# A change to a kernel

A Trainium2 kernel in Tile. Each change is traced through the code before it is run; then its result is given, and at the end why.

## The inputs

The reference program's inputs, by name, type and shape:

~~~text
x: float32 [2, 256, 64, 64]
L0_conv_w_qkv: float32 [768, 256]
L0_conv_w_proj: float32 [256, 256]
L1_conv_g_w: float32 [256, 256]
L1_conv_g_b: float32 [256]
L1_conv_theta_w: float32 [64, 64]
L1_conv_theta_b: float32 [64]
L1_conv_phi_w: float32 [64, 192]
L1_conv_phi_b: float32 [64]
L1_conv_W_w: float32 [256, 256]
L1_conv_W_b: float32 [256]
L1_conv_bn_gamma: float32 [256]
L1_conv_bn_beta: float32 [256]
L1_conv_bn_mean: float32 [256]
L1_conv_bn_var: float32 [256]
~~~

## The kernel

This version passes the check below.

~~~python
import math
from contextlib import ExitStack
import concourse.bass as bass
import concourse.tile as tile
from concourse import mybir
from concourse._compat import with_exitstack
from concourse.masks import make_identity
F32 = mybir.dt.float32
BF16 = mybir.dt.bfloat16
AF = mybir.ActivationFunctionType
ALU = mybir.AluOpType
AX = mybir.AxisListType
B, C, HH, WW = 2, 256, 64, 64
N = HH * WW
HEADS, D = 8, 32
QH = 4
QUADS = HEADS // QH
CM = C // 4
M = N // 4
P = 128
NC = C // P
NB = 512
NI = N // NB
NJ = N // P
EPS = 1e-5
G_B, W_B, GAMMA, BETA, MEAN, VAR, THETA_B, PHI_B = 0, 2, 4, 6, 8, 10, 12, 13
NPAR = 14
@with_exitstack
def conv_attention(
    ctx: ExitStack,
    tc: tile.TileContext,
    x: bass.AP,
    wqk: bass.AP,
    wv: bass.AP,
    wproj: bass.AP,
    gw: bass.AP,
    ww: bass.AP,
    thetaw: bass.AP,
    phiw: bass.AP,
    params: bass.AP,
    out: bass.AP,
):
    nc = tc.nc
    scale = 1.0 / math.sqrt(D)
    ONES, TWOS = 6, 5
    const = ctx.enter_context(tc.tile_pool(name="const", bufs=1))
    big = ctx.enter_context(tc.tile_pool(name="big", bufs=1))
    xs = ctx.enter_context(tc.tile_pool(name="xs", bufs=1))
    qkv = ctx.enter_context(tc.tile_pool(name="qkv", bufs=2))
    work = ctx.enter_context(tc.tile_pool(name="work", bufs=2))
    probs = ctx.enter_context(tc.tile_pool(name="probs", bufs=1))
    ps_s = ctx.enter_context(tc.tile_pool(name="ps_s", bufs=2, space=bass.MemoryType.PSUM))
    spare = ctx.enter_context(
        tc.tile_pool(name="spare", bufs=2, space=bass.MemoryType.DRAM)
    )
    ps_m = ctx.enter_context(tc.tile_pool(name="ps_m", bufs=4, space=bass.MemoryType.PSUM))
    def scores(name):
        return ps_s.tile([P, 2, NB], F32, tag="s", name=name)
    def scratch(name):
        return ps_m.tile([P, NB], F32, tag="m", name=name)
    def single(name):
        return probs.tile([P, 2, NB], F32, tag="one", name=name, bufs=ONES)
    def double(name):
        return probs.tile([P, 2, 2, NB], F32, tag="two", name=name, bufs=TWOS)
    wqk_sb = const.tile([P, NC, QUADS, 2, P], F32, name="wqk_sb")
    wv_sb = const.tile([P, NC, C], F32, name="wv_sb")
    par = const.tile([P, NPAR], F32, name="par")
    def load_x(b, i, t):
        nc.sync.dma_start(
            out=t, in_=x[b].rearrange("(o p) n -> p o n", p=P)[:, :, bass.ts(i, NB)]
        )
        return t
    nc.scalar.dma_start(out=wqk_sb, in_=wqk.rearrange("(o p) a t m -> p o a t m", p=P))
    nc.scalar.dma_start(out=wv_sb, in_=wv.rearrange("(o p) m -> p o m", p=P))
    nc.scalar.dma_start(out=par, in_=params)
    def late_weights(b):
        t = xs.tile([P, NC, NB], F32, tag="x", name=f"weights_{b}")
        project_w = t[:, 0, :].rearrange("p (c m) -> p c m", c=NC)
        phi_w = t[:, 1, :C].rearrange("p (c m) -> p c m", c=NC)
        theta_w = t[:CM, 1, C : C + 2 * CM]
        nc.sync.dma_start(out=project_w, in_=wproj.rearrange("(o p) m -> p o m", p=P))
        nc.sync.dma_start(out=theta_w, in_=thetaw)
        nc.sync.dma_start(out=phi_w[CM:P, 0, :], in_=phiw[0 : P - CM, :])
        nc.sync.dma_start(out=phi_w[:, 1, :], in_=phiw[P - CM :, :])
        return project_w, theta_w, phi_w
    ident = work.tile([P, P], F32, tag="r", name="ident", bufs=1)
    make_identity(nc, ident)
    ident_b = const.tile([P, P], BF16, name="ident_b")
    nc.vector.tensor_copy(ident_b, ident)
    ones = const.tile([P, P], F32, name="ones")
    nc.gpsimd.memset(ones, 1.0)
    ones_b = const.tile([P, P], BF16, name="ones_b")
    nc.vector.tensor_copy(ones_b, ones)
    bn_scale = const.tile([P, NC], F32, name="bn_scale")
    bn_shift = const.tile([P, NC], F32, name="bn_shift")
    nc.vector.tensor_scalar_add(bn_scale, par[:, VAR : VAR + NC], EPS)
    nc.scalar.activation(bn_scale, bn_scale, AF.Sqrt)
    nc.scalar.activation(bn_shift, bn_scale, AF.Exp)
    nc.vector.reciprocal(bn_scale, bn_scale)
    nc.vector.tensor_mul(bn_scale, bn_scale, par[:, GAMMA : GAMMA + NC])
    nc.vector.tensor_sub(bn_shift, par[:, W_B : W_B + NC], par[:, MEAN : MEAN + NC])
    nc.vector.tensor_mul(bn_shift, bn_shift, bn_scale)
    nc.vector.tensor_add(bn_shift, bn_shift, par[:, BETA : BETA + NC])
    t = const.tile([P, NB // P, QH, D], BF16, name="terms")
    nc.gpsimd.memset(t, 0.0)
    def negate(name, neg):
        rest = work.tile([P, NB // P, QH], F32, tag="rest", name=f"rest_{name}")
        nc.gpsimd.tensor_copy(t[:, :, :, 0], neg)
        nc.gpsimd.tensor_sub(rest, neg, t[:, :, :, 0])
        nc.gpsimd.tensor_copy(t[:, :, :, 1], rest)
        nc.gpsimd.tensor_sub(rest, rest, t[:, :, :, 1])
        nc.gpsimd.tensor_copy(t[:, :, :, 2], rest)
        def rows():
            pt = scratch(f"pt_{name}")
            for j in range(NB // P):
                nc.tensor.matmul(
                    pt[:, bass.ts(j, P)],
                    t[:, j].rearrange("p h d -> p (h d)"),
                    ident_b,
                    start=True,
                    stop=True,
                )
            to = work.tile([P, NB], BF16, tag="rows", name=f"rows_{name}")
            nc.scalar.copy(to, pt)
            return to
        return rows
    QUAD = [(b, qd) for b in range(B) for qd in range(QUADS)]
    q, k, v, kd = {}, {}, {}, {}
    held = {}
    def make(what, n, i):
        b, qd = QUAD[n]
        if (b, i) not in held:
            name = f"x_{what}_{n}_{i}"
            held.clear()
            held[b, i] = load_x(b, i, xs.tile([P, NC, NB], F32, tag="x", name=name))
        xc = held[b, i]
        name = f"{what}_{b}_{qd}_{i}"
        pq = scratch(name)
        if what == "v":
            if i == 0:
                v[n] = qkv.tile([P, NJ, QH, D], F32, tag="v", name=f"v_{n}")
            for j in range(NB // P):
                for c in range(NC):
                    nc.tensor.matmul(
                        pq[:, bass.ts(j, P)],
                        xc[:, c, bass.ts(j, P)],
                        wv_sb[:, c, bass.ts(qd, P)],
                        start=(c == 0),
                        stop=(c == NC - 1),
                    )
                if j % 2 == 1:
                    yield
            nc.scalar.copy(v[n][:, bass.ts(i, NB // P)].rearrange("p j h d -> p (j h d)"), pq)
            return
        for c in range(NC):
            nc.tensor.matmul(
                pq,
                wqk_sb[:, c, qd, 0 if what == "q" else 1, :],
                xc[:, c, :],
                start=(c == 0),
                stop=(c == NC - 1),
            )
            yield
        if what == "q":
            to = q[n, i] = qkv.tile([P, NB], F32, tag="q", name=f"q_{n}_{i}", bufs=3)
        else:
            if i == 0:
                k[n] = qkv.tile([P, N], F32, tag="k", name=f"k_{n}")
            to = k[n][:, bass.ts(i, NB)]
        nc.scalar.copy(to, pq)
        if what == "k" and i % 2 == 0 and i > 0 and n == 0:
            between(n, i // 2 - 1)
        if what == "k" and i == NI - 1 and n == 0:
            rounds(n)
        if what == "k" and i % 2 == 1 and n == 0:
            if i == 1:
                kd[n] = qkv.tile([P, NI // 4, NB], F32, tag="kd", name=f"kd_{n}")
            differences(n, i // 2, (kd[n] if i < NI // 2 else last_kd)[:, i // 2 % (NI // 4), :])
        elif what == "k" and i == NI // 2 - 1:
            kd[n] = qkv.tile([P, NI // 4, NB], F32, tag="kd", name=f"kd_{n}")
            for c in range(2):
                differences(n, c, kd[n][:, c, :])
    last_kd = const.tile([P, NI // 4, NB], F32, name="last_kd")
    def differences(n, c, to):
        two = k[n][:, bass.ts(c, 2 * NB)]
        nc.gpsimd.tensor_sub(to, two[:, NB:], two[:, :NB])
    mid_kd = const.tile([P, NI // 2 - 1, NB], F32, name="mid_kd")
    turn_kd = const.tile([P, NB // P - 1, P], F32, name="turn_kd")
    def between(n, c):
        two = k[n][:, NB * (2 * c + 1) : NB * (2 * c + 3)]
        nc.gpsimd.tensor_sub(mid_kd[:, c, :], two[:, NB:], two[:, :NB])
    def rounds(n):
        nc.gpsimd.tensor_sub(
            turn_kd,
            k[n][:, P:NB].rearrange("p (a n) -> p a n", n=P),
            k[n][:, N - NB : N - P].rearrange("p (a n) -> p a n", n=P),
        )
    def renew(i, j, n):
        if (i, j) == (NI - 1, NJ - 6):
            between(n + 1, 0)
        elif (i, j) == (NI - 1, NJ - 4):
            between(n + 1, 1)
        elif (i, j) == (NI - 1, NJ - 2):
            differences(n + 1, 2, last_kd[:, 0, :])
            between(n + 1, 2)
        elif (i, j) == (0, 0):
            differences(n, 3, last_kd[:, 1, :])
        elif (i, j) == (0, 2):
            rounds(n)
    def during(n, i):
        if i < NI - 2:
            return [("q", n, i + 2), ("k", n + 1, i), ("v", n + 1, i)]
        if i == NI - 2:
            return [("k", n + 1, i), ("k", n + 1, i + 1), ("q", n + 1, 0)]
        return [("v", n + 1, i - 1), ("v", n + 1, i), ("q", n + 1, 1)]
    reduced, cut = None, None
    LEAST = -3.4028234663852886e38
    part = const.tile([P, NB // P, QH, NI], F32, name="part")
    nc.vector.memset(part, LEAST)
    def product(n, i, g, h, keys, ps=None):
        if ps is None:
            ps = scratch(f"ps_{n}_{i}_{g}_{h}")
        nc.tensor.matmul(
            ps,
            q[n, i][bass.ts(h, D), bass.ts(g, P)],
            keys[bass.ts(h, D), :],
            start=True,
            stop=True,
        )
        return ps
    def plain(n, i, g, h, j):
        nonlocal reduced
        ps = product(n, i, g, h, k[n][:, bass.ts(j, NB)])
        reduced = nc.vector.tensor_reduce(part[:, g, h, j : j + 1], ps, AX.X, ALU.max)
    def pair(n, i, g, h, jp):
        nonlocal cut
        ps = product(n, i, g, h, (kd[n] if jp < NI // 4 else last_kd)[:, jp % (NI // 4), :])
        over = work.tile([P, NB], F32, tag="over", name=f"over_{n}_{i}_{g}_{h}")
        cut = nc.scalar.activation(over, ps, AF.Relu)
        yield
        joint(product(n, i, g, h, k[n][:, bass.ts(2 * jp, NB)]), over, g, h, jp)
        yield
    def joint(ps, over, g, h, jp):
        nonlocal reduced
        reduced = nc.vector.tensor_tensor_reduce(
            out=ps,
            in0=ps,
            in1=over,
            scale=1.0,
            scalar=LEAST,
            op0=ALU.add,
            op1=ALU.max,
            accum_out=part[:, g, h, 2 * jp : 2 * jp + 1],
        )
    def first_block():
        order = [(jp, g) for jp in range(NI // 2) for g in range(NB // P)]
        over = {}
        for slot in range(2 * len(order) + 1):
            todo = []
            for two, at in ((0, slot), (2, slot - 1)):
                if not 0 <= at < 2 * len(order):
                    continue
                jp, g = order[at // 2]
                if two == 0 and at % 2 == 0:
                    t = double(f"over_{jp}_{g}")
                    over[at // 2] = t.rearrange("p a b n -> p (a b) n")
                s = scores(f"ps_{jp}_{g}_{at % 2}") if two else None
                if at % 2 == 0:
                    keys = (kd[0] if jp < NI // 4 else last_kd)[:, jp % (NI // 4), :]
                else:
                    keys = k[0][:, bass.ts(2 * jp, NB)]
                for h in (two, two + 1):
                    ps = product(0, 0, g, h, keys, s[:, h - 2, :] if two else None)
                    todo.append((ps, over[at // 2][:, h, :], g, h, jp, at % 2))
            for ps, o, g, h, jp, second in todo:
                if second:
                    joint(ps, o, g, h, jp)
                else:
                    nc.scalar.activation(o, ps, AF.Relu)
            yield
    G = NB // P
    def of_head(n, i, h):
        chunks = 0 if h < 2 else NI // 2 if i == 0 and n > 0 else NI
        pairs = [(g, jp) for jp in range(chunks // 2) for g in range(G)]
        plains = [(g, j) for g in range(G) for j in range(chunks, NI)]
        if h == 3:
            if not plains:
                g, jp = pairs.pop()
                plains = [(g, 2 * jp), (g, 2 * jp + 1)]
            plain(n, i, plains[0][0], h, plains[0][1])
            plains = plains[1:]
            yield
        for x in pairs:
            yield from pair(n, i, x[0], h, x[1])
        for x in plains:
            plain(n, i, x[0], h, x[1])
            yield
    def maxima(n, i):
        if (n, i) == (0, 0):
            yield from first_block()
        else:
            heads = [of_head(n, i, h) for h in range(QH)]
            for step in range(G * NI):
                for two in (0, 1), ((2, 3) if step % 2 == 0 else (3, 2)):
                    for h in two:
                        next(heads[h])
                    yield
        neg = work.tile([P, NB // P, QH], F32, tag="neg", name=f"neg_{n}_{i}")
        nc.vector.tensor_reduce(neg, part, AX.X, ALU.max, negate=True)
        rows.append(negate(f"{n}_{i}", neg))
        if i == 0 and n > 0:
            nc.vector.memset(part[:, :, 2:, :], LEAST)
    rows = []
    def all_maxima():
        for n in range(len(QUAD)):
            for i in range(NI):
                yield from maxima(n, i)
    maxes = all_maxima()
    def advance(steps, n=1):
        for _ in range(n):
            next(steps, None)
    seen = set()
    def make_rows():
        for i, r in enumerate(rows):
            if callable(r):
                if i in seen:
                    rows[i] = r()
                seen.add(i)
    def attend(b, y):
        class Block:
            def __init__(self, qd, i):
                self.n, self.qd, self.i = QUAD.index((b, qd)), qd, i
                self.name = f"{b}_{qd}_{i}"
                self.rows = self.n * NI + i
                self.num = y[:, qd, bass.ts(i, NB)]
                self.sums = {}
                self.last = []
        def keys(j):
            return j % NI * (NB // P) + j // NI
        def score(s, pair, blk, j):
            c, a = j % NI, j // NI
            if j == 0:
                kj = k[blk.n][:, :P]
            elif c == 0:
                kj = turn_kd[:, a - 1, :]
            else:
                made = mid_kd if c % 2 == 0 else kd[blk.n] if c < NI // 2 else last_kd
                at = c // 2 - 1 if c % 2 == 0 else c // 2 % 2
                kj = made[:, at, bass.ts(a, P)]
            for t in range(2):
                h = 2 * pair + t
                nc.tensor.matmul(
                    s[:, t, :],
                    kj[bass.ts(h, D), :],
                    q[blk.n, blk.i][bass.ts(h, D), :],
                    start=False,
                    stop=True,
                    skip_group_check=j > 0,
                )
        def subtract(s, pair, blk):
            for t in range(2):
                h = 2 * pair + t
                nc.tensor.matmul(
                    s[:, t, :],
                    ones_b[bass.ts(h, D), :],
                    rows[blk.rows][bass.ts(h, D), :],
                    start=True,
                    stop=False,
                )
        def weigh(blk, j, p):
            w = scratch(f"w_{blk.name}_{j}")
            for h in range(QH):
                nc.tensor.matmul(
                    w[bass.ts(h, D), :],
                    v[blk.n][:, keys(j), h, :],
                    p[h // 2][:, h % 2, :],
                    start=True,
                    stop=True,
                )
            if j == 0:
                nc.vector.tensor_copy(blk.num, w)
            else:
                nc.vector.tensor_add(blk.num, blk.num, w)
        added = None
        def add(blk, j, p, two):
            nonlocal added
            if j == 0:
                blk.sums[0] = p[0]
            elif j % 2 and (blk.n, blk.i) == (len(QUAD) - 1, NI - 1):
                if j == 1:
                    blk.last.append(p[0])
                else:
                    nc.vector.tensor_add(blk.last[0], blk.last[0], p[0])
            elif j < NJ - 1:
                added = nc.gpsimd.tensor_add(blk.sums[0], blk.sums[0], p[0])
            if j % 2:
                n = 1 + j // 2 % 2
                if j < 4:
                    blk.sums[n] = two
                else:
                    sent = nc.gpsimd.dma_start(out=blk.sums[n], in_=two, accum_op=ALU.add)
            if j == NJ - 1 and (blk.n, blk.i) != (len(QUAD) - 1, NI - 1):
                with tc.issue_after(sent.ins):
                    added = nc.gpsimd.tensor_add(blk.sums[0], blk.sums[0], p[0])
        def normalize(blk):
            theirs = [blk.sums[n][:, j] for j in range(2) for n in (1, 2)]
            if (blk.qd, blk.i) != (QUADS - 1, NI - 1):
                with tc.issue_after(added.ins):
                    nc.gpsimd.dma_start(out=blk.sums[1], in_=blk.sums[2], accum_op=ALU.add)
                yield
                theirs = [single(f"whole_{blk.name}")]
                with tc.issue_after(added.ins):
                    nc.gpsimd.tensor_add(theirs[0], blk.sums[1][:, 0], blk.sums[1][:, 1])
                yield
            den = scratch(f"den_{blk.name}")
            mine = [[blk.sums[0], *blk.last], theirs]
            for n in range(max(map(len, mine))):
                for h in range(QH):
                    those = mine[h // 2]
                    if n < len(those):
                        nc.tensor.matmul(
                            den[bass.ts(h, D), :],
                            ones[:, :D],
                            those[n][:, h % 2, :],
                            start=(n == 0),
                            stop=(n == len(those) - 1),
                        )
            r = work.tile([P, NB], F32, tag="r", name=f"r_{blk.name}", bufs=1)
            nc.scalar.copy(r, den)
            yield
            if (blk.qd, blk.i) == (QUADS - 1, NI - 1):
                nc.vector.reciprocal(r, r)
            else:
                flat = [spare.tile([QH, NB], F32, tag=f"flat{a}", name=f"flat{a}_{blk.name}") for a in range(2)]
                few = work.tile([P, NB // D], F32, tag="few", name=f"few_{blk.name}")
                nc.sync.dma_start(out=flat[0], in_=r[::D, :])
                nc.sync.dma_start(out=few, in_=flat[0].rearrange("h (c e) -> (h c) e", c=D))
                for _ in range(5):
                    yield
                with tc.issue_after(reduced.ins):
                    nc.vector.reciprocal(few, few)
                nc.sync.dma_start(out=flat[1].rearrange("h (c e) -> (h c) e", c=D), in_=few)
                for h in range(QH):
                    nc.sync.dma_start(
                        out=r[bass.ts(h, D), :], in_=flat[1][h : h + 1, :].broadcast_to([D, NB])
                    )
                for _ in range(13):
                    yield
            with tc.issue_after(added.ins):
                nc.gpsimd.tensor_mul(blk.num, blk.num, r)
        waiting, normal = None, iter(())
        for qd in range(QUADS):
            for i in range(NI):
                blk = Block(qd, i)
                items = [x for x in during(blk.n, i) if x[1] < len(QUAD)]
                both = [None, None]
                for j in range(NJ):
                    if j % 2 == 0:
                        two = double(f"p_{blk.name}_{j}_1")
                    p = [single(f"p_{blk.name}_{j}_0"), two[:, j % 2]]
                    for pair in (1, 0):
                        if j == 0:
                            s = both[pair] = scores(f"s_{blk.name}_{j}_{pair}")
                            subtract(s, pair, blk)
                            advance(maxes)
                            score(s, pair, blk, j)
                        else:
                            s = both[pair]
                            score(s, pair, blk, j)
                            advance(maxes)
                        with ExitStack() as order:
                            if cut is not None:
                                order.enter_context(tc.issue_after(cut.ins))
                            nc.scalar.activation(p[pair], s, AF.Exp, scale=scale)
                    if waiting is not None:
                        weigh(*waiting)
                        if j == 0:
                            normal = normalize(waiting[0])
                    add(blk, j, p, two)
                    waiting = blk, j, p
                    if j in (1, 5) or j >= AFTER:
                        advance(normal)
                    if j % 2 == 0:
                        make_rows()
                        if i > 0 and blk.n + 1 < len(QUAD) or i == 0 and blk.n > 0:
                            with tc.issue_after(added.ins) if added else ExitStack():
                                renew(i, j, blk.n)
                    elif j % 8 == 3 and j > 8 and items:
                        advance(make(*items.pop(0)), 9)
        weigh(*waiting)
        return normalize(blk)
    def project(b, y, normal, wproj_sb):
        for i in range(NI):
            if i == NI // 2:
                for _ in normal:
                    pass
            cols = bass.ts(i, NB)
            xc = load_x(b, i, single(f"x_res_{b}_{i}"))
            s = scores(f"proj_{b}_{i}")
            for o in range(NC):
                for c in range(NC):
                    nc.tensor.matmul(
                        s[:, o, :],
                        wproj_sb[:, c, bass.ts(o, P)],
                        y[:, c, cols],
                        start=(c == 0),
                        stop=(c == NC - 1),
                    )
            nc.vector.tensor_add(y[:, :, cols], s, xc)
    def pooled(ap):
        return ap.rearrange("p (r a w b) -> p r w a b", a=2, w=WW // 2, b=2)
    def non_local(b, y, theta_w, phi_w):
        theta = [double(f"theta_{b}_{t}") for t in range(2)]
        sums = double(f"sums1_{b}")
        theta = [t[:, a, c, :] for t in theta for a in range(2) for c in range(2)]
        kv = qkv.tile([P, M + NC * M + M - 2 * P], F32, tag="k", name=f"kv_{b}")
        phi = kv[:, :M]
        dphi = kv[:, (1 + NC) * M :]
        wg = kv[:, M : (1 + NC) * M].rearrange("p (m o) -> p m o", o=C)
        gs = qkv.tile([P, NC * (M + 2 * C)], F32, tag="v", name=f"g_{b}")
        g, gw_sb, ww_sb = (
            gs[:, NC * a : NC * z].rearrange("p (c m) -> p c m", c=NC)
            for a, z in ((0, M), (M, M + C), (M + C, M + 2 * C))
        )
        nc.sync.dma_start(out=gw_sb, in_=gw.rearrange("(o p) m -> p o m", p=P))
        nc.sync.dma_start(out=ww_sb, in_=ww.rearrange("(o p) m -> p o m", p=P))
        for i in range(NI):
            cols, small = bass.ts(i, NB), bass.ts(i, NB // 4)
            s = scores(f"tp_{b}_{i}")
            with ExitStack() as order:
                if i:
                    order.enter_context(tc.issue_after(last_g.ins))
                nc.tensor.matmul(s[:, 0, :], theta_w, y[:CM, 0, cols], start=True, stop=True)
            nc.tensor.matmul(
                s[:, 1, :], phi_w[CM:, 0, :], y[CM:, 0, cols], start=True, stop=False
            )
            nc.tensor.matmul(s[:, 1, :], phi_w[:, 1, :], y[:, 1, cols], start=False, stop=True)
            nc.scalar.activation(
                theta[i], s[:, 0, :], AF.Identity, bias=par[:, THETA_B : THETA_B + 1]
            )
            nc.vector.tensor_reduce(
                phi[:, small].rearrange("p (r w) -> p r w", w=WW // 2),
                pooled(s[:, 1, :]),
                AX.XY,
                ALU.max,
            )
            nc.vector.tensor_scalar_add(
                phi[:, small], phi[:, small], par[:, PHI_B : PHI_B + 1]
            )
            s = scores(f"g_{b}_{i}")
            for o in range(NC):
                for c in range(NC):
                    last_g = nc.tensor.matmul(
                        s[:, o, :],
                        gw_sb[:, c, bass.ts(o, P)],
                        y[:, c, cols],
                        start=(c == 0),
                        stop=(c == NC - 1),
                    )
                nc.vector.tensor_reduce(
                    g[:, o, small].rearrange("p (r w) -> p r w", w=WW // 2),
                    pooled(s[:, o, :]),
                    AX.XY,
                    ALU.max,
                )
                nc.vector.tensor_scalar_add(
                    g[:, o, small], g[:, o, small], par[:, G_B + o : G_B + o + 1]
                )
        nc.gpsimd.tensor_sub(dphi, phi[:, 2 * P :], phi[:, : M - 2 * P])
        for t in range(M // P // 2):
            a = scratch(f"wg_{b}_{t}")
            for j in range(2):
                for c in range(NC):
                    nc.tensor.matmul(
                        a[:, bass.ts(j, C)],
                        g[:, c, bass.ts(2 * t + j, P)],
                        ww_sb[:, c, :],
                        start=(c == 0),
                        stop=(c == NC - 1),
                    )
            nc.scalar.copy(
                wg[:, bass.ts(t, 2), :].rearrange("p m o -> p (m o)"), a
            )
        ready = []
        def maxima1():
            for i in range(NI):
                neg = work.tile([P, NB // P, QH], F32, tag="neg1", name=f"neg1_{b}_{i}")
                nc.gpsimd.memset(neg, 0.0)
                for g in range(NB // P):
                    f = scores(f"f_{b}_{i}_{g}")
                    for h in range(2):
                        half = bass.ts(h, CM)
                        nc.tensor.matmul(
                            f[:, h, :],
                            theta[i][half, bass.ts(g, P)],
                            phi[half, bass.ts(h, NB)],
                            start=True,
                            stop=True,
                        )
                    nc.vector.tensor_reduce(neg[:, g, 0:1], f, AX.XY, ALU.max, negate=True)
                    if g < NB // P - 1:
                        yield
                nc.vector.tensor_copy(neg[:, :, 2], neg[:, :, 0])
                ready.append(negate(f"l1_{b}_{i}", neg))
                yield
        maxes1 = maxima1()
        dst = out[b].rearrange("(o p) n -> p o n", p=P)
        last = M // P // 2 - 1
        acc, waiting = {}, None
        def weigh(i, t, p):
            if t == 0:
                acc[i] = [scratch(f"y_{b}_{i}_0"), scratch(f"y_{b}_{i}_1")]
                acc[i].append(sums[:, i // 2 % 2, i % 2, :])
                nc.gpsimd.tensor_add(acc[i][NC], p[:, 0, :], p[:, 1, :])
            else:
                for j in range(2):
                    nc.gpsimd.tensor_add(acc[i][NC], acc[i][NC], p[:, j, :])
            for j in range(2):
                edge = dict(start=(t == 0 and j == 0), stop=(t == last and j == 1))
                for o in range(NC):
                    nc.tensor.matmul(
                        acc[i][o], wg[:, 2 * t + j, bass.ts(o, P)], p[:, j, :], **edge
                    )
            if t == last:
                finish.append(i)
        finish = []
        def result(i):
            cols = bass.ts(i, NB)
            z = single(f"z_{b}_{i}")
            den = scratch(f"den1_{b}_{i}")
            nc.tensor.matmul(den, ones, acc[i][NC], start=True, stop=True)
            r = work.tile([P, NB], F32, tag="r", name=f"r1_{b}_{i}", bufs=1)
            nc.vector.reciprocal(r, den)
            for o in range(NC):
                nc.vector.scalar_tensor_tensor(
                    z[:, o, :], acc[i][o], bn_scale[:, o : o + 1], r, ALU.mult, ALU.mult
                )
                nc.vector.scalar_tensor_tensor(
                    z[:, o, :], z[:, o, :], bn_shift[:, o : o + 1], y[:, o, cols], ALU.add, ALU.add
                )
            nc.sync.dma_start(out=dst[:, :, cols], in_=z)
        advance(maxes1, NB // P + 2)
        later = ready[0]()
        for i in range(NI):
            rows = later
            for t in range(last + 1):
                if t == 0:
                    s = scores(f"f2_{b}_{i}")
                for h in range(2):
                    half = bass.ts(h, CM)
                    keys = phi if t == 0 else dphi[:, 2 * P * (t - 1) :]
                    nc.tensor.matmul(
                        s[:, h, :],
                        keys[half, bass.ts(h, P)],
                        theta[i][half, :],
                        start=(t == 0),
                        stop=(t > 0),
                        skip_group_check=t > 0,
                    )
                for h in range(2):
                    half = bass.ts(h, CM)
                    if t == 0:
                        nc.tensor.matmul(
                            s[:, h, :], ones_b[half, :], rows[half, :], start=False, stop=True
                        )
                p = single(f"p1_{b}_{i}_{t}")
                nc.scalar.activation(p, s, AF.Exp)
                if waiting is not None:
                    weigh(*waiting)
                waiting = (i, t, p)
                if finish:
                    result(finish.pop())
                if t == last and i + 1 < NI:
                    later = ready[i + 1]()
                advance(maxes1)
        weigh(*waiting)
        result(finish.pop())
    LEAD = 4
    AFTER = 8
    x0 = big.tile([P, NC, N], F32, tag="y", name="x0")
    for i in range(NI):
        held[0, i] = load_x(0, i, x0[:, :, bass.ts(i, NB)])
    for what, i in (("k", 0), ("k", 1), ("q", 0)):
        advance(make(what, 0, i), 3)
    for what, i in [("k", i) for i in range(2, NI)] + [("v", 0), ("v", 1)]:
        advance(make(what, 0, i), 3)
        advance(maxes, G)
    advance(maxes)
    advance(make("q", 0, 1), 3)
    for i in range(2, NI):
        advance(maxes)
        advance(make("v", 0, i), 3)
        if i in (3, 5):
            make_rows()
    advance(maxes, 2 * LEAD - NI + 2)
    held.clear()
    for b in range(B):
        y = big.tile([P, NC, N], F32, tag="y", name=f"y{b}")
        normal = attend(b, y)
        project_w, *conv_w = late_weights(b)
        project(b, y, normal, project_w)
        non_local(b, y, *conv_w)
_OUT = (B, C, HH, WW)
def _layouts(i):
    import numpy as np
    def t(w):
        return np.ascontiguousarray(np.asarray(w).T)
    def channels(v):
        v = np.asarray(v)
        if v.shape[0] < P:
            v = np.tile(v, P // v.shape[0])
        return v.reshape(-1, P).T
    wt = t(i["L0_conv_w_qkv"])
    q, k = (wt[:, s * C : (s + 1) * C].reshape(C, QUADS, P) for s in range(2))
    names = ["g_b", "W_b", "bn_gamma", "bn_beta", "bn_mean", "bn_var", "theta_b", "phi_b"]
    return {
        "x": np.ascontiguousarray(i["x"]).reshape(B, C, N),
        "wqk": np.ascontiguousarray(np.stack([q, k], axis=2)),
        "wv": np.ascontiguousarray(wt[:, 2 * C :]),
        "wproj": t(i["L0_conv_w_proj"]),
        "gw": t(i["L1_conv_g_w"]),
        "ww": t(i["L1_conv_W_w"]),
        "thetaw": np.tile(t(i["L1_conv_theta_w"]), (1, 2)),
        "phiw": np.tile(t(i["L1_conv_phi_w"]), (1, 2)),
        "params": np.ascontiguousarray(
            np.concatenate([channels(i["L1_conv_" + n]) for n in names], axis=1)
        ),
    }
def kernel(**inputs):
    import concourse.bacc as bacc
    from concourse.bass_utils import run_bass_kernel_spmd
    nc = bacc.Bacc("TRN2", target_bir_lowering=False, num_devices=1)
    arrays, args = {}, []
    for name, a in _layouts(inputs).items():
        arrays[f"in_{name}_dram"] = a
        args.append(
            nc.dram_tensor(
                f"in_{name}_dram", a.shape, mybir.dt.from_np(a.dtype), kind="ExternalInput"
            ).ap()
        )
    args.append(nc.dram_tensor("out_0_dram", (B, C, N), F32, kind="ExternalOutput").ap())
    with tile.TileContext(nc) as tc:
        conv_attention(tc, *args)
    r = run_bass_kernel_spmd(nc, [arrays], core_ids=[0])
    return r.results[0]["out_0_dram"].reshape(_OUT)
~~~

## The check

Each version is built for the chip and then run in the instruction-level simulator with its race detector on. The run must end, and the outputs must be finite and agree with the reference within bounds. A version can fail by a data race, a semaphore race, a deadlock, NaN or inf, wrong values, a read of memory that it has not written, or a refusal by the build. The simulator fills memory that was never written with NaN and refuses most reads of bytes that still belong to an earlier tile. Tile gives a tile its slot at its first write; tiles of one tag take their slots in the order in which the code first writes them, while other ready work may be reordered; a deadlock over slots is found when the kernel is built.

## Change 1, to the kernel above

~~~diff
--- before.py
+++ after.py
@@ -103,7 +103,7 @@
     nc.vector.tensor_add(bn_shift, bn_shift, par[:, BETA : BETA + NC])
     t = const.tile([P, NB // P, QH, D], BF16, name="terms")
     nc.gpsimd.memset(t, 0.0)
-    def negate(name, neg):
+    def negate(name, neg, layer=0):
         rest = work.tile([P, NB // P, QH], F32, tag="rest", name=f"rest_{name}")
         nc.gpsimd.tensor_copy(t[:, :, :, 0], neg)
         nc.gpsimd.tensor_sub(rest, neg, t[:, :, :, 0])
@@ -120,7 +120,10 @@
                     start=True,
                     stop=True,
                 )
-            to = work.tile([P, NB], BF16, tag="rows", name=f"rows_{name}")
+            if layer == 0:
+                to = work.tile([P, NB], BF16, tag="rows", name=f"rows_{name}", bufs=1)
+            else:
+                to = work.tile([P, 2, NB], BF16, tag="over", name=f"rows_{name}")[:, 0, :]
             nc.scalar.copy(to, pt)
             return to
         return rows
@@ -207,12 +210,22 @@
             differences(n, 3, last_kd[:, 1, :])
         elif (i, j) == (0, 2):
             rounds(n)
+    first_kd = {}
     def during(n, i):
         if i < NI - 2:
-            return [("q", n, i + 2), ("k", n + 1, i), ("v", n + 1, i)]
+            return {11: [("q", n, i + 2)], NJ - 2: [("k", n + 1, i), ("v", n + 1, i)]}
         if i == NI - 2:
-            return [("k", n + 1, i), ("k", n + 1, i + 1), ("q", n + 1, 0)]
-        return [("v", n + 1, i - 1), ("v", n + 1, i), ("q", n + 1, 1)]
+            return {
+                11: [("k", n + 1, i), ("v", n + 1, i)],
+                19: [("q", n + 1, 0)],
+                NJ - 2: [("k", n + 1, i + 1), ("v", n + 1, i + 1)],
+            }
+        return {7: [("q", n + 1, 1)]}
+    def before_all(n):
+        held.clear()
+        first_kd[n] = xs.tile([P, NI // 4, NB], F32, tag="x", name=f"first_kd_{n}")
+        for c in range(2):
+            differences(n, NI // 4 + c, first_kd[n][:, c, :])
     reduced, cut = None, None
     LEAST = -3.4028234663852886e38
     part = const.tile([P, NB // P, QH, NI], F32, name="part")
@@ -234,7 +247,8 @@
         reduced = nc.vector.tensor_reduce(part[:, g, h, j : j + 1], ps, AX.X, ALU.max)
     def pair(n, i, g, h, jp):
         nonlocal cut
-        ps = product(n, i, g, h, (kd[n] if jp < NI // 4 else last_kd)[:, jp % (NI // 4), :])
+        those = kd[n] if jp < NI // 4 else first_kd[n] if i == 0 and n > 0 else last_kd
+        ps = product(n, i, g, h, those[:, jp % (NI // 4), :])
         over = work.tile([P, NB], F32, tag="over", name=f"over_{n}_{i}_{g}_{h}")
         cut = nc.scalar.activation(over, ps, AF.Relu)
         yield
@@ -280,7 +294,7 @@
             yield
     G = NB // P
     def of_head(n, i, h):
-        chunks = 0 if h < 2 else NI // 2 if i == 0 and n > 0 else NI
+        chunks = 0 if h < 2 else NI
         pairs = [(g, jp) for jp in range(chunks // 2) for g in range(G)]
         plains = [(g, j) for g in range(G) for j in range(chunks, NI)]
         if h == 3:
@@ -308,8 +322,6 @@
         neg = work.tile([P, NB // P, QH], F32, tag="neg", name=f"neg_{n}_{i}")
         nc.vector.tensor_reduce(neg, part, AX.X, ALU.max, negate=True)
         rows.append(negate(f"{n}_{i}", neg))
-        if i == 0 and n > 0:
-            nc.vector.memset(part[:, :, 2:, :], LEAST)
     rows = []
     def all_maxima():
         for n in range(len(QUAD)):
@@ -335,6 +347,7 @@
                 self.num = y[:, qd, bass.ts(i, NB)]
                 self.sums = {}
                 self.last = []
+                self.apart = None
         def keys(j):
             return j % NI * (NB // P) + j // NI
         def score(s, pair, blk, j):
@@ -379,6 +392,9 @@
                 )
             if j == 0:
                 nc.vector.tensor_copy(blk.num, w)
+            elif j == NJ - LEAD - 2 and (blk.n, blk.i) != (len(QUAD) - 1, NI - 1):
+                blk.apart = work.tile([P, NB], F32, tag="apart", name=f"w_{blk.name}", bufs=1)
+                nc.scalar.copy(blk.apart, w)
             else:
                 nc.vector.tensor_add(blk.num, blk.num, w)
         added = None
@@ -444,7 +460,13 @@
                     nc.sync.dma_start(
                         out=r[bass.ts(h, D), :], in_=flat[1][h : h + 1, :].broadcast_to([D, NB])
                     )
-                for _ in range(13):
+                for _ in range(4):
+                    yield
+            if blk.apart is not None:
+                with tc.issue_after(added.ins):
+                    nc.gpsimd.tensor_add(blk.num, blk.num, blk.apart)
+            if (blk.qd, blk.i) != (QUADS - 1, NI - 1):
+                for _ in range(8):
                     yield
             with tc.issue_after(added.ins):
                 nc.gpsimd.tensor_mul(blk.num, blk.num, r)
@@ -452,7 +474,7 @@
         for qd in range(QUADS):
             for i in range(NI):
                 blk = Block(qd, i)
-                items = [x for x in during(blk.n, i) if x[1] < len(QUAD)]
+                items = during(blk.n, i)
                 both = [None, None]
                 for j in range(NJ):
                     if j % 2 == 0:
@@ -485,8 +507,12 @@
                         if i > 0 and blk.n + 1 < len(QUAD) or i == 0 and blk.n > 0:
                             with tc.issue_after(added.ins) if added else ExitStack():
                                 renew(i, j, blk.n)
-                    elif j % 8 == 3 and j > 8 and items:
-                        advance(make(*items.pop(0)), 9)
+                        if (i, j) == (NI - 1, 8) and blk.n + 1 < len(QUAD):
+                            with tc.issue_after(added.ins):
+                                before_all(blk.n + 1)
+                    for item in items.get(j, ()):
+                        if item[1] < len(QUAD):
+                            advance(make(*item), 9)
         weigh(*waiting)
         return normalize(blk)
     def project(b, y, normal, wproj_sb):
@@ -601,7 +627,7 @@
                     if g < NB // P - 1:
                         yield
                 nc.vector.tensor_copy(neg[:, :, 2], neg[:, :, 0])
-                ready.append(negate(f"l1_{b}_{i}", neg))
+                ready.append(negate(f"l1_{b}_{i}", neg, 1))
                 yield
         maxes1 = maxima1()
         dst = out[b].rearrange("(o p) n -> p o n", p=P)
~~~

### Trace

1. The diff, hunk by hunk:
   - `negate` gains `layer`. Layer 0 rows use tag "rows" with `bufs=1`. Layer 1 rows take a [P, 2, NB] BF16 tile of tag "over".
   - `during` becomes a dict keyed by j. `before_all` adds `first_kd[n]`, in tag "x" (one slot).
   - `pair` selects `first_kd`. `of_head` uses 8 chunks for heads 2 and 3. The memset of `part[:, :, 2:, :]` goes.
   - `weigh` copies one product into `apart` (new tag, one slot). `normalize` adds it and yields 4 + 8 times instead of 13.
   - The j loop calls `before_all` at (7, 8) and issues makes from `items.get(j)`.

2. Position of the maxima. The prologue makes 32 + 1 + 6 + 2 = 41 advances. `first_block` yields 33 times, so 8 yields of (0,1) are done. Each later maxima has 64 yields and each block 64 advances. Therefore maxima (n,i+1) ends, and (n,i+2) starts, at j = 28 of block i, with one step per j.

3. Are k and q ready for maxima (n+1,0), which starts in block 6 at j = 28? `q(n+1,0)` is made at 19. Head 3's first plain, after `pairs.pop()` gives (3,3), reads chunk 6, made at j = 11 of block 6. Heads 0 and 1 read chunk 7 at step 7, block 7 j = 3; it is made in block 6 at 30. Chunks 0 to 5 come at j = 30 of blocks 0 to 5. `kd[n+1]` comes with chunk 3. `q(n+1,1)` is made in block 7 at j = 7, its maxima at 28. `q(n,i+2)` at 11 is before 28, and its third slot belonged to `q(n,i-1)`, already finished. All writes precede the reads.

4. `first_kd`. Pairs with jp = 2 begin at step 16, block 7 j = 12; jp = 3 ends at j = 27. `before_all(n+1)` runs at j = 8 and writes both halves from chunks 4/5 and 6/7, which exist. The x slot was used by the make at j = 7, whose matmuls come earlier in the code. The next x tile is loaded at block (n+1,0) j = 11, or by `late_weights` after n = 1; both follow the last read. `held.clear()` prevents a stale x from being reused. For n = 0 the choice stays `last_kd`. No slot cycle appears.

5. `last_kd`, `mid_kd` and `turn_kd` for n+1. `last_kd[:, 0]` is renewed at j = 30, after its last score at j = 29. Half 1 is renewed in the next block at j = 0. Maxima (n+1,1) needs them at its step 16, j = 12 of that block. Maxima (n+1,0) no longer touches them. Closed.

6. `part` without the memset. Heads 2 and 3 write even indices by `joint`; odd ones stay LEAST from the initial memset. The exception is (3, head 3), where plain chunks 6 and 7 are rewritten each time, index 7 at the last step. Heads 0 and 1 write all eight. No stale maximum from an earlier block survives.

7. One "rows" slot. `negate` of (n,i+1) happens at j = 28, `make_rows` marks it then and calls it at j = 30. The previous rows are read only by `subtract` at j = 0. For batch 0, rows[16] is written in block (1,7) and must live through `non_local`. A layer 1 tile of the same tag would wait on it for ever; layer 1 uses "over", which avoids this.

8. Is "over" itself free there? After 8 yields of maxima (2,1), head 3 has done plain, Relu, joint, Relu: one `over` tile awaits its joint in `attend(1)`. Head 2 has closed its pair. So one of two slots is held through `non_local`. Layer 1: `ready[i+1]()` is written at t == last, while rows i is read only at t = 0 of block i. One slot therefore serves all eight in turn, as slots come from a free pool at first write. Steady maxima need at most two. [:, 1, :] of the BF16 tile is never read, and both shapes take 2048 bytes.

9. `apart`. `NJ - LEAD - 2` = 26, so the ScalarE copy from PSUM occurs in iteration j = 27. In the next block `normalize` is advanced at 1, 5, 8, then each j: den at 8, five yields at 9 to 13, four at 14 to 17, the addition at 18, eight yields at 18 to 25, the multiplication at 26. The addition at 18 precedes the next copy at 27, so one slot suffices. Each product enters `num` once. Block (1,7) is drained in `project`, which adds before multiplying; the final block has `apart` None and keeps the direct add. GpSimd reads only SBUF there.

10. v. Chunk i of n+1 is made in block i, 6 at j = 11 and 7 at j = 30 of block 6. `v[n+1]` gets its slot in block (n,0) at 30, after the old quad's last `weigh` at j = 0. For batch 0 `g_0` takes the slot of `v[1]`, not `v[2]`.

11. Space, bytes per partition. const: 4096 + 2048 + 64 + 256 + 512 + 256 + 64 + 1024 + 4096 + 6144 + 1536 + 512 = 20608. big 32768, xs 4096. qkv: 32768 + 32768 + 8192 + 6144 = 79872. work: r 2048, rest 128, rows 1024, over 4096, neg 128, neg1 128, few 128, apart 2048 = 9728. probs: 24576 + 40960 = 65536. Total 212608. The Trainium skill ("SBUF — State Buffer") gives about 208 KiB usable. It fits with about 200 bytes left, which is tight but inside. PSUM is unchanged: 4 + 4 banks.

12. Order on the queues. The two `issue_after(added.ins)` additions only put GpSimd work behind earlier GpSimd work. The sync load at j = 11 waits on reads issued long before. No cycle of engines appears.

13. Forecast: no fault was found. The riskiest accesses are the layer 1 rows in "over" while head 3's tile is held, closed by the t = 0 read preceding `later = ready[i + 1]()`, and `first_kd` in the x slot, closed by its write at j = 8 before the read at 12. The space margin is the remaining doubt.

Verdict before the run: it passes the check (chance of passing: 80 in 100).

### Result

The version passed the check.

## Why change 1 passed

A near version deadlocked:

~~~text
DeadlockException: Deadlock detected!
Tile x_k_3_0_17879 (needed by I-17880, InstDMACopy from kernel.py::69) is waiting for a slot of tag 'x' of pool 'xs' (bufs=1); all of that tag's slots are held by x_q_2_2_17325.
Tile rows_l1_0_0_16341 (needed by I-16342, InstTensorCopy from kernel.py::124) is waiting for a slot of tag 'rows' of pool 'work' (bufs=1); all of that tag's slots are held by rows_2_0_16018.
Tile neg1_0_4_16558 (needed by I-16559, InstMemset from kernel.py::611) is waiting for a slot of tag 'neg1' of pool 'work' (bufs=2); all of that tag's slots are held by neg1_0_2_16386, neg1_0_3_16472.
[cut]
~~~

From that version to this one:

~~~diff
--- before.py
+++ after.py
@@ -104,5 +104,5 @@
     t = const.tile([P, NB // P, QH, D], BF16, name="terms")
     nc.gpsimd.memset(t, 0.0)
-    def negate(name, neg):
+    def negate(name, neg, layer=0):
         rest = work.tile([P, NB // P, QH], F32, tag="rest", name=f"rest_{name}")
         nc.gpsimd.tensor_copy(t[:, :, :, 0], neg)
@@ -121,5 +121,8 @@
                     stop=True,
                 )
-            to = work.tile([P, NB], BF16, tag="rows", name=f"rows_{name}", bufs=1)
+            if layer == 0:
+                to = work.tile([P, NB], BF16, tag="rows", name=f"rows_{name}", bufs=1)
+            else:
+                to = work.tile([P, 2, NB], BF16, tag="over", name=f"rows_{name}")[:, 0, :]
             nc.scalar.copy(to, pt)
             return to
@@ -625,5 +628,5 @@
                         yield
                 nc.vector.tensor_copy(neg[:, :, 2], neg[:, :, 0])
-                ready.append(negate(f"l1_{b}_{i}", neg))
+                ready.append(negate(f"l1_{b}_{i}", neg, 1))
                 yield
         maxes1 = maxima1()
~~~

The risk is the single `rows` slot. Maxima (2,0) ends in block (1,7) at j = 28, and `make_rows` writes `rows_2_0` at j = 30. Its reader, `subtract`, runs at j = 0 of the first block of `attend(1)`, after `non_local(0)` in the code. A layer 1 tile of tag "rows" must then wait for a slot whose holder is released only later.

The near version does this. Its message has `rows_l1_0_0` waiting for 'rows' (bufs=1), held by `rows_2_0`. The waits on `x_k_3_0` and `neg1_0_4` are likely consequences. The kernel before the change was protected by the work pool's `bufs=2`.

Here `ready.append(negate(..., 1))` sends the tile to tag "over". Eight yields of maxima (2,1) leave head 3 at plain, Relu, joint, Relu, so one `over` tile is held; head 2 has closed its pair, so the other slot is free. Layer 1 reads a row at t = 0 and writes the next at t = 3, so that slot serves all eight.

The rule, slot at first write and write order within a tag, comes from the check's text; the message is consistent with it. A second `rows` slot would make 213632 bytes against the about 208 KiB that the Trainium skill's page "SBUF — State Buffer" gives (not run).

On a chip. No chip run of this version is shown, and a pass in the simulator leaves that open.

The trace in hindsight. Step 8 decided it, with step 7 giving the hazard; step 7 describes the two tiles of tag "rows" in the near version's message, and step 8 counts the slots of "over".

Step 6, "Heads 0 and 1 write all eight", is false for maxima (0,0): `first_block` sends every head through `joint`, which writes indices 0, 2, 4 and 6; the odd ones stay LEAST. For the same reason "plain chunks 6 and 7 are rewritten each time" is false for maxima (0,0), where (3, head 3) gets index 6 from `joint` and index 7 stays LEAST. The step's conclusion stands.

Step 5, "Maxima (n+1,0) no longer touches them", is false as a change: with `NI // 2 if i == 0 and n > 0` its pairs had jp 0 and 1 only, which read `kd`.

The recount agrees elsewhere: 41 advances, normalize at 8, 18 and 26, 212608 bytes with about 200 left. The pass settles the space doubt of step 13 for the build. No step rested on left-out lines.

To carry over. When a tag is cut to one slot, look for a tile written before another phase and read after it. If that phase's tiles move to a second tag, count which of its slots a suspended generator still holds there.
